# A change to a kernel

A Trainium2 kernel in raw Bass. Each change is traced through the code before it is run; then its result is given, and at the end why.

## The inputs

From the reference program:

~~~python
kernel_name = 'mk_seq_postln_d1_jaxref_r4_9fa705'
~~~

The reference program's inputs, by name, type and shape:

~~~text
L0_attn_x: float32 [8, 1024, 256]
L0_attn_w_qkv: float32 [768, 256]
L0_attn_b_qkv: float32 [768]
L0_attn_w_lepe: float32 [256, 1, 3]
L0_attn_b_lepe: float32 [256]
L0_ffn_k0: bool [512, 1024]
L0_ffn_k1: bool [1024, 1024]
L0_ffn_k2: bool [1024, 256]
L0_ffn_s0: float32 []
L0_ffn_s1: float32 []
L0_ffn_s2: float32 []
~~~

## The kernel

This version passes the check below. Parts that the changes do not touch are left out, as marked.

~~~python
from contextlib import ExitStack
import numpy as np
import concourse.bass as bass
from concourse import mybir
ALU = mybir.AluOpType
ACT = mybir.ActivationFunctionType
AXIS_XY = mybir.AxisListType.XY
AXIS_X = mybir.AxisListType.X
F32 = mybir.dt.float32
I32 = mybir.dt.int32
F16 = mybir.dt.float16
U8 = mybir.dt.uint8
P = 128
NB, N, C = 8, 1024, 256
H, D = 16, 16
F = 1024
T = N // P
KC = C // P
KF = F // P
PAIRS = H // 2
STEPS = NB * PAIRS * T
BATCH = PAIRS * T
RING = 4
LEAD = 4
BUFFERS = 3
PARTS = 2
ROWS = P // 2
STACK = 3 * D
LIMIT_SCALE = 2.0 ** 12
MAX_ONES = 2.0 ** 15
LIMIT_INPUT = 2.0 ** 14
LEAST_INPUT = 1e-20
EPS = 1e-5
H_SCALE = 2.0 ** 11
Y0_SCALE = 2.0 ** 6
Y1_SCALE = 2.0 ** -4
ELU_OPS, ROTATE_OPS, SPLIT_OPS = 4, 6, 6
SIDE_OPS = ELU_OPS + ROTATE_OPS + SPLIT_OPS
SCALE_OPS = (2, 5)
BOUND_OPS = (2, 3)
PART_OPS = 3 * KC
LEPE_OPS = 14
MAX_LOAD = 16 * 2 * PARTS
LN_OPS = T
LOAD = 16 * 8
O_ROWS_STEP, RECIPROCAL_STEP, MAX_ROWS_STEP = 2, 3, 5
Q_AT = 6
V_AT = {1: (46, 47, 48, 49)}
K_AT, SCALE_AT = {1: 22}, ({}, {1: 28})
STATS_AT = {**{6 + t // 2: (0, t) for t in range(0, T, 2)}, 27: (1, 4), 29: (1, 6), 59: (1, 0), 61: (1, 2)}
MOMENTS_AT = {10: 0, 31: 1}
NORMALISE_AT = ({13: 0, 14: 2, 15: 4, 16: 6}, {37 + t: t for t in range(T)})
COPY_V_AT = {3: (0, 1, 2, 3, 4, 7), 1: (7,), 5: (7,)}
WEIGHTS_AT = tuple(s for s in range(10, BATCH) if s % T in (1, 4, 5, 6, 7) and not 22 <= s <= 26)[:2 * KF + KF // 2]
INPUT_MAXIMA_AT, BOUND_AT = 55, 59
def k_at(c):
    return K_AT.get(c, 28)
def spacing(c):
    return 1 if c == 1 else 2
def v_at(c):
    return V_AT.get(c, (46, 51, 52, 53))
def scale_at(c, which):
    return SCALE_AT[which].get(c, (15, 40)[which])
def pieces_of(unit):
    return [(unit, part) for part in range(2 if unit[0] in ("L1", "L2") else 1)]
def proj_units(c, which):
    return [("proj", c, 2 * which + ct, half) for ct in range(2) for half in range(2)]
def hT_units(m, th):
    return [("hT", m, th, kc) for kc in range(KC)]
def hidden_units(layer, m, th, us=range(KF)):
    return [(layer, m, th, u) for u in us]
def out_units(m, th):
    return [("L2", m, th, i) for i in range(2)]
def v_units(c):
    return [("V", c, i) for i in range(4)]
START_UNITS = [*proj_units(0, 0), *proj_units(0, 1), ("scale", 0, 0), ("scale", 0, 1), *v_units(0),
               ("bound", 0), ("bound", 1)]
TAIL = NB - 1
WARM_UP = 14
LATE_UNITS = [("L1", TAIL - 1, 1, KF - 1), *out_units(TAIL - 1, 1)]
END_UNITS = [*LATE_UNITS, *hT_units(TAIL, 0), *hT_units(TAIL, 1),
             *hidden_units("L0", TAIL, 0), *hidden_units("L1", TAIL, 0), *hidden_units("L0", TAIL, 1),
             *out_units(TAIL, 0), *hidden_units("L1", TAIL, 1), *out_units(TAIL, 1)]
def dealt():
    at = {s: [] for s in range(STEPS)}
    def deal(step, units, a_step=1):
        for i, piece in enumerate(piece for u in units for piece in pieces_of(u)):
            at[step + i // a_step].append(piece)
    for c in range(1, NB):
        b = (c - 1) * BATCH
        for i, unit in enumerate(proj_units(c, 0)):
            deal(b + Q_AT + spacing(c) * i, [unit])
        deal(b + scale_at(c, 0), [("scale", c, 0)])
        for i, unit in enumerate(proj_units(c, 1)):
            deal(b + k_at(c) + spacing(c) * i, [unit])
        deal(b + scale_at(c, 1), [("scale", c, 1)])
        for step, unit in zip(v_at(c), v_units(c)):
            deal(b + step, [unit])
        if c + 1 < NB:
            deal(b + BOUND_AT, [("bound", c + 1)])
    for m in range(NB - 1):
        b = (m + 1) * BATCH
        deal(b + 19, hT_units(m, 0), 2)
        deal(b + 20, hT_units(m, 1), 2)
        deal(b + 22, hidden_units("L0", m, 0), 2)
        if m < TAIL - 1:
            deal(b + 26, hidden_units("L1", m, 0, range(1)))
            for i, piece in enumerate(piece for u in hidden_units("L1", m, 0, range(1, 3)) for piece in pieces_of(u)):
                at[b + 29 + 2 * i].append(piece)
            deal(b + 36, hidden_units("L1", m, 0, range(3, KF)))
            deal(b + 47, hidden_units("L0", m, 1), 2)
            deal(b + 54, out_units(m, 0))
            deal(b + 58, hidden_units("L1", m, 1, range(6)))
            for i, piece in enumerate(piece for u in hidden_units("L1", m, 1, range(6, KF)) for piece in pieces_of(u)):
                at[b + 71 + 2 * i].append(piece)
            deal(b + 79, out_units(m, 1))
        else:
            deal(b + 26, hidden_units("L1", m, 0))
            deal(b + 42, hidden_units("L0", m, 1), 2)
            deal(b + 46, out_units(m, 0))
            deal(b + 50, hidden_units("L1", m, 1, range(KF - 1)))
    for pieces in at.values():
        pieces.sort(key=lambda piece: piece[0][0] not in ("scale", "bound"))
    return at
DEALT = dealt()
def ends_unit(piece):
    return piece == pieces_of(piece[0])[-1]
def done_within(s):
    return [u for u, part in DEALT[s][:-1] if ends_unit((u, part))] if 0 <= s < STEPS else []
def done_behind(s):
    return [u for u, part in DEALT[s][-1:] if ends_unit((u, part))] if 0 <= s < STEPS else []
def own_units(s):
    n, kt = divmod(s, T)
    units = []
    if kt == O_ROWS_STEP and n > 0:
        units.append(("O rows", n - 1))
    if kt == MAX_ROWS_STEP and n + 1 < NB * PAIRS:
        units.append(("max rows", n + 1))
    return units
HIDDEN = ("hT", "L0", "L1")
READERS = {"S": ("scores", "scores"), "T": ("scores_T", "scores_T"), "proj": ("act", "act"),
           "hT": ("act", "dve"), "L0": ("act", "dve"), "L1": ("act", "dve"), "L2": ("dve", "dve"), "V": ("dve", "dve"),
           "O rows": ("act", "act"), "max rows": ("dve", "dve"), "scale": ("dve", "dve"), "bound": ("dve", "dve")}
def program_order():
    for u in START_UNITS:
        yield u, True, True, True
    for v in range(T + LEAD):
        if v == T + 1:
            yield ("max rows", 0), True, True, True
        for h in range(2):
            for half in range(2):
                yield ("S", v, h, half), True, True, True
    for s in range(STEPS + 1):
        for h in range(2):
            for half in range(2):
                if s + T + LEAD < STEPS:
                    yield ("S", s + T + LEAD, h, half), True, True, True
                if s < STEPS:
                    yield ("T", s, 1 - h, half), True, True, True
            if h == 0:
                for u in done_behind(s - 1):
                    yield u, False, False, True
                for u in own_units(s) if s < STEPS else ():
                    yield u, True, True, True
                for u, part in DEALT.get(s, ()):
                    ends = ends_unit((u, part))
                    yield u, part == 0, ends, ends and u not in done_behind(s)
            elif s > 0:
                yield PV, False, False, False
    for u in [("O rows", NB * PAIRS - 1), *END_UNITS]:
        yield u, True, True, True
PV = ("PV",)
WRITING = {"S": 0.25, "T": 0.25, "PV": 0.9, "O rows": 0.15, "max rows": 0.15, "scale": 0.1, "bound": 0.1}
DENSE_WRITING = 1.4
READING = {"scores": 0.62, "scores_T": 0.48, "act": 0.65, "dve": 0.65}
class Units:
    BANKS = 7
    def __init__(self, psum, full, free):
        self.psum, self.full, self.free = psum, full, free
        self.bank, self.before, self.nth_full, self.nth_free = {}, {}, {}, {}
        self.hi = {}
        full_count, free_count, user, waited = {}, {}, {}, {}
        pending, taken, free_at, engine_at, now = {}, set(), {}, {}, 0.0
        for u, takes, ends, read in program_order():
            if takes:
                self.bank[u] = min((bank for bank in range(self.BANKS) if bank not in taken),
                                   key=lambda bank: (free_at.get(bank, 0.0), bank))
                now = max(now, free_at.get(self.bank[u], 0.0))
                taken.add(self.bank[u])
                pending[u] = user.get(self.bank[u])
                user[self.bank[u]] = u
            if takes or ends or not read:
                now += WRITING.get(u[0], DENSE_WRITING)
            if ends:
                first, last = READERS[u[0]]
                full_count[first] = full_count.get(first, 0) + 1
                free_count[last] = free_count.get(last, 0) + 1
                self.nth_full[u], self.nth_free[u] = full_count[first], free_count[last]
                if u[0] in HIDDEN:
                    self.hi[u] = len(self.hi) + 1
            if read:
                done = now
                for reader in dict.fromkeys(READERS[u[0]]):
                    engine = "act" if reader in ("act", "scores_T") else "dve"
                    done = engine_at[engine] = max(done, engine_at.get(engine, 0.0)) + READING[reader]
                free_at[self.bank[u]] = done
                taken.remove(self.bank[u])
        for u, takes, ends, read in program_order():
            if takes:
                self.before[u] = None
                before = pending[u]
                if before is not None:
                    e, n = READERS[before[0]][1], self.nth_free[before]
                    if n > waited.get(e, 0):
                        self.before[u] = (e, n)
                        waited[e] = n
    def out(self, unit):
        return self.psum[:, self.bank[unit], :]
    def full_sem(self, unit):
        return self.full[READERS[unit[0]][0]]
    def free_sem(self, unit):
        return self.free[READERS[unit[0]][1]]
    def wait_free(self, eng, unit):
        if self.before[unit] is not None:
            e, n = self.before[unit]
            eng.wait_ge(self.free[e], n)
    def wait_full(self, eng, unit):
        eng.wait_ge(self.full_sem(unit), self.nth_full[unit])
    def wait_read(self, eng, unit):
        eng.wait_ge(self.free_sem(unit), self.nth_free[unit])
def wait(eng, sem, value):
    if value > 0:
        eng.wait_ge(sem, value)
def build(nc, x, xT, wT, b_qk, b_v, w_lepe, b_lepe, cos, sin, k0, k1, k2, s0, s1, s2, out):
    with ExitStack() as ctx:
        def sb(name, shape, dt):
            return ctx.enter_context(nc.sbuf_tensor(name, shape, dt))
        def sem(name):
            return ctx.enter_context(nc.semaphore(name))
        q_scratch = nc.dram_tensor("q_scratch", [NB, PARTS, 2, P, N], F16)
        k_scratch = nc.dram_tensor("k_scratch", [NB, PARTS, 2, P, N], F16)
# ... lines 242 to 250 left out
        w0 = sb("w0", [P, KC, F], F16)
        w1 = sb("w1", [P, KF, F], F16)
        w2 = sb("w2", [P, KF, C], F16)
        rope = sb("rope", [P, 2, N], F32)
        cos_sb, sin_sb = rope[:, 0], rope[:, 1]
        work = sb("work", [P, 4, N], F32)
        parts = sb("parts", [P, PARTS, N], F16)
        hT = sb("hT", [P, 2, KC, N], F16)
        h0T = sb("h0T", [P, 2, KF, N // 2], F16)
        h1T = sb("h1T", [P, 2, KF, N // 2], F16)
        o_sb = sb("o_sb", [P, 512], F32)
        lepe_rows = sb("lepe_rows", [P, 5, C], F32)
# ... lines 263 to 265 left out
        sums = sb("sums", [P, 2], F32)
# ... lines 267 to 298 left out
        def work_of(c, which):
            return work_k if which == 1 and c <= 1 else work[:]
        def rows_of(m):
            return rows[m % BUFFERS]
        def parts_of(t, n):
            return t[:].rearrange("p k n -> p (k n)").bitcast(F16).rearrange("p (k a n) -> p k a n", a=PARTS, n=n)
        x_staged = work[:, 0:KC]
        xT_parts, wT_parts = parts_of(xT_sb, N), parts_of(wT_sb, 3 * C)
        k0_u8 = stage0[:, 0:2 * KC * F].rearrange("p (k n) -> p k n", n=F)
        k2_u8 = stage0[:, 2 * KC * F:2 * KC * F + KF * C].rearrange("p (k n) -> p k n", n=C)
        k1_u8 = stage1[:, 0:KF * F].rearrange("p (k n) -> p k n", n=F)
        unit_banks = ctx.enter_context(nc.psum_tensor("unit_banks", [P, Units.BANKS, 512], F32))
        def bounds_done(c):
            return BOUND_OPS[0] + c * BOUND_OPS[1]
        o_bank = ctx.enter_context(nc.psum_tensor("o_bank", [P, 512], F32))
        unit_full = {"scores": sem("scores_full"), "scores_T": sem("scores_T_full"),
                     "act": sem("unit_full_for_act"), "dve": sem("unit_full_for_dve")}
        unit_free = {"scores": sem("scores_read"), "scores_T": sem("scores_T_read"),
                     "act": sem("unit_read_by_act"), "dve": sem("unit_read_by_dve")}
        w_q_loaded = sem("w_q_loaded")
        w_kv_loaded = sem("w_kv_loaded")
        bias_loaded = sem("bias_loaded")
        rows_loaded = sem("rows_loaded")
        start_hi = sem("start_hi")
        start_split = sem("start_split")
        start_rotated = sem("start_rotated")
        start_written = [sem(f"start_written_{i}") for i in range(2)]
        k_loaded = sem("k_loaded")
        s_loaded = sem("s_loaded")
        xT_loaded = sem("xT_loaded")
        x_loaded = sem("x_loaded")
        stack_loaded = [sem(f"stack_loaded{i}") for i in range(RING)]
        max_loaded = sem("max_loaded")
        edges_loaded = sem("edges_loaded")
        scratch_written = sem("scratch_written")
        out_stored = sem("out_stored")
        pool_setup = sem("pool_setup")
        dve_setup = sem("dve_setup")
        weights_ready = sem("weights_ready")
        max_joined = sem("max_joined")
        max_split = sem("max_split")
        sums_joined = sem("sums_joined")
        scale_made = sem("scale_made")
        in_max_taken = sem("in_max_taken")
        in_bound_joined = sem("in_bound_joined")
        bound_made = sem("bound_made")
        w_parts_made = sem("w_parts_made")
        x_parts_made = sem("x_parts_made")
        exp_scale_taken = sem("exp_scale_taken")
        pv_done = sem("pv_done")
        o_copied = sem("o_copied")
        v_copied = sem("v_copied")
        reciprocal_done = sem("reciprocal_done")
        attn_written = sem("attn_written")
        sum_ready = sem("sum_ready")
        lepe_done = sem("lepe_done")
        elu_done = sem("elu_done")
        split_done = sem("split_done")
        ln_stats = [sem(f"ln_stats{i}") for i in range(2)]
        ln_moments_made = [sem(f"ln_moments_made{i}") for i in range(2)]
        ln_powered = [sem(f"ln_powered{i}") for i in range(2)]
        ln_scale = [sem(f"ln_scale{i}") for i in range(2)]
        ln_done = [sem(f"ln_done{i}") for i in range(2)]
        tail_done = [sem(f"tail_normalised_by_dve{i}") for i in range(2)]
        hi_ready = sem("hi_ready")
        units = Units(unit_banks, unit_full, unit_free)
        block = ctx.enter_context(nc.Block())
        q_rows = q_scratch.ap().rearrange("b t c (i h) n -> b (t c i) (h n)", h=H)
        k_rows = k_scratch.ap().rearrange("b t c (i h) n -> b (t c i) (h n)", h=H)
        def rotate(combine, w, step):
            step(combine(w[:, 1], w[:, 2], sin_sb, ALU.mult))
            step(combine(w[:, 3], w[:, 0], cos_sb, ALU.mult))
            step(combine(w[:, 3], w[:, 3], w[:, 1], ALU.subtract))
            step(combine(w[:, 1], w[:, 0], sin_sb, ALU.mult))
            step(combine(w[:, 2], w[:, 2], cos_sb, ALU.mult))
            step(combine(w[:, 1], w[:, 1], w[:, 2], ALU.add))
        def pair_of_attn(n):
            j = n % PAIRS
            return attn[:, :, 2 * D * j:2 * D * (j + 1)].rearrange("p t (h d) -> p t h d", d=D)
        def o_of_pair(n):
            return o_rows_sb[:, n % 2].rearrange("p (g c) -> p g c", c=32)[:, :, 0:D]\
                .rearrange("p (t h) d -> p t h d", h=2)
        def rden_of_pair():
            return rden[:].rearrange("p (t h) -> p t h", h=2).unsqueeze(3).to_broadcast([P, T, 2, D])
        @block.sync
        def _(sp):
            def load_q_stack(n):
                b, j, r = n // PAIRS, n % PAIRS, n % RING
                for h in range(2):
                    cols = slice((2 * j + h) * N, (2 * j + h + 1) * N)
                    hi, lo_end, row = slice(0, D), 2 * D, h * ROWS
                    sp.dma_start(q_stack[row:row + lo_end, r], q_rows[b, 0:lo_end, cols]).then_inc(stack_loaded[r], 16)
                    sp.dma_start(q_stack[row + lo_end:row + STACK, r], q_rows[b, hi, cols]).then_inc(stack_loaded[r], 16)
            def load_k_stack(n):
                b, j, r = n // PAIRS, n % PAIRS, n % RING
                for h in range(2):
                    cols = slice((2 * j + h) * N, (2 * j + h + 1) * N)
                    hi, lo_end, row = slice(0, D), 2 * D, h * ROWS
                    sp.dma_start(k_stack[row:row + D, r], k_rows[b, hi, cols]).then_inc(stack_loaded[r], 16)
                    sp.dma_start(k_stack[row + D:row + STACK, r], k_rows[b, 0:lo_end, cols])\
                      .then_inc(stack_loaded[r], 16)
            def load_max(n):
                units.wait_read(sp, ("max rows", n))
                for h in range(2):
                    for p in range(PARTS):
                        row = h * ROWS + STACK + p
                        sp.dma_start(q_stack[row:row + 1, n % RING].rearrange("o (t q) -> o t q", q=P),
                                     max_rows[h * T:(h + 1) * T, p, :]).then_inc(max_loaded, 16)
            def load_edges(c):
                units.wait_read(sp, ("V", c, 3))
                sp.dma_start(v_ext[1:P, 0, :], v_ext[0:P - 1, T, :]).then_inc(edges_loaded, 16)
                sp.dma_start(v_ext[0:P - 1, T + 1, :], v_ext[1:P, 1, :]).then_inc(edges_loaded, 16)
            def load_freed_stack(n):
                if n + RING < NB * PAIRS:
                    units.wait_full(sp, ("T", n * T + T - 1, 0, 1))
                    wait(sp, scratch_written, (n + RING) // PAIRS * 64)
                    load_q_stack(n + RING)
                    load_k_stack(n + RING)
            def store_out(m):
                sp.wait_ge(ln_done[1], (m + 1) * T)
                sp.dma_start(out[m], rows_of(m)[:]).then_inc(out_stored, 16)
            def store_tiles(first, end, by_act, by_dve):
                sp.wait_ge(ln_done[1], (NB - 1) * T + by_act)
                wait(sp, tail_done[1], by_dve)
                sp.dma_start(out[NB - 1][:, first:end], rows_of(NB - 1)[:, first:end]).then_inc(out_stored, 16)
            sp.dma_start(wT_sb[:, :, 0:2 * P], wT[:, :, 0:2 * P]).then_inc(w_q_loaded, 16)
            sp.dma_start(xT_sb[:], xT[0]).then_inc(xT_loaded, 16)
            sp.dma_start(bias_qk[:], b_qk).then_inc(bias_loaded, 16)
            sp.dma_start(wT_sb[:, :, 2 * P:], wT[:, :, 2 * P:]).then_inc(w_kv_loaded, 16)
            for i, s in enumerate((s0, s1, s2)):
                sp.dma_start(s_in[:, i:i + 1], s.partition_broadcast(P)).then_inc(s_loaded, 16)
            sp.dma_start(rope[:, 0], cos).then_inc(rows_loaded, 16)
# ... lines 431 to 437 left out
            sp.dma_start(k2_u8, k2.rearrange("(k p) n -> p k n", p=P)).then_inc(k_loaded, 16)
            for i, half in enumerate((parts[:], parts_b)):
                sp.wait_ge(start_split, i + 1)
                sp.dma_start(q_scratch.ap()[0, :, i].rearrange("t p n -> p t n"), half).then_inc(start_written[i], 16)
# ... lines 442 to 473 left out
            sp.wait_ge(out_stored, 16 * (NB + 2))
        @block.tensor
        def _(pe):
            def scores(v, h, half):
                r, t, row = v // T % RING, v % T, h * ROWS
                unit = ("S", v, h, half)
                units.wait_free(pe, unit)
                nc.tensor.matmul(units.out(unit), q_stack[row:row + STACK, r, t * P:(t + 1) * P],
                                 k_stack[row:row + STACK, r, half * 512:(half + 1) * 512],
                                 start=True, stop=True).then_inc(units.full_sem(unit), 1)
            def scores_T(s, h, half):
                r, kt = s // T % RING, s % T
                row, end = h * ROWS, h * ROWS + STACK + PARTS
                unit = ("T", s, h, half)
                units.wait_free(pe, unit)
                nc.tensor.matmul(units.out(unit), k_stack[row:end, r, kt * P:(kt + 1) * P],
                                 q_stack[row:end, r, half * 512:(half + 1) * 512],
                                 start=True, stop=True).then_inc(units.full_sem(unit), 1)
            def scores_both(s, h):
                for half in range(2):
                    if s + T + LEAD < STEPS:
                        scores(s + T + LEAD, h, half)
                    scores_T(s, 1 - h, half)
            def head_bounds(unit):
                _, c, w = unit
                pe.wait_ge(dve_setup, 3)
                pe.wait_ge(sums_joined, 2 * c + w + 1)
                units.wait_free(pe, unit)
                bank, total = units.out(unit), sums[:, w:w + 1]
                nc.tensor.matmul(bank[:, 0:1], same_head[:], total, start=True, stop=True, skip_group_check=True)
                nc.tensor.matmul(bank[:, 1:1 + H], total.to_broadcast([P, P]), head_mask[:], start=True, stop=True,
                                 skip_group_check=True).then_inc(units.full_sem(unit), 1)
            def weighted_v(s, half):
                n, kt = divmod(s, T)
                if kt == 0 and half == 0:
                    pe.wait_ge(v_copied, n + 1)
                    wait(pe, o_copied, n)
                units.wait_read(pe, ("T", s, 0, half))
                for parity in range(2):
                    for h in range(2):
                        g = 2 * parity + h
                        p = probs[:, 2 * (kt % 2) + h, half * 512:(half + 1) * 512].rearrange("p (b f q) -> p b f q", f=2, q=P)
                        o = o_bank[32 * g:32 * g + 32, half * 256:(half + 1) * 256].rearrange("p (b q) -> p b q", q=P)
                        done = nc.tensor.matmul(o, v_pair[:, n % RING, kt, h, :], p[:, :, parity, :],
                                                start=kt == 0 and half == 0, stop=kt == T - 1, skip_group_check=True)
                done.then_inc(pv_done, 1)
            def max_rows_T(unit):
                pe.wait_ge(max_joined, unit[1] + 1)
                units.wait_free(pe, unit)
                nc.tensor.transpose(units.out(unit)[0:2 * T, 0:P], max_both[:], ident[:]).then_inc(units.full_sem(unit), 1)
            def o_rows(unit):
                pe.wait_ge(o_copied, unit[1] + 1)
                units.wait_free(pe, unit)
                for blk in range(4):
                    done = nc.tensor.transpose(units.out(unit)[:, blk * P:(blk + 1) * P],
                                               o_sb[:, blk * P:(blk + 1) * P], ident[:])
                done.then_inc(units.full_sem(unit), 1)
            def products(c, out, w, x, kc, w_moving=False):
                if c == 0:
                    terms = [(wT_sb[:, kc, w], xT_sb[:, kc, x])]
                else:
                    terms = [(wT_parts[:, kc, a, w], xT_parts[:, kc, b, x]) for a, b in ((0, 0), (0, 1), (1, 0))]
                for i, (ws, xs) in enumerate(terms):
                    kept, moved = (xs, ws) if w_moving else (ws, xs)
                    done = nc.tensor.matmul(out, kept, moved, start=kc == 0 and i == 0,
                                            stop=kc == KC - 1 and i == len(terms) - 1)
                return done
            def project(unit):
                _, c, ct, half = unit
                if c == 0:
                    pe.wait_ge(xT_loaded, 16)
                elif ct % 2 == 0 and half == 0:
                    pe.wait_ge(w_parts_made, PART_OPS)
                    pe.wait_ge(x_parts_made, c * PART_OPS)
# ... lines 548 to 550 left out
                for kc in range(KC):
                    done = products(c, units.out(unit), slice(ct * P, (ct + 1) * P), slice(half * 512, (half + 1) * 512), kc)
                done.then_inc(units.full_sem(unit), 1)
            def project_v(unit):
                _, c, i = unit
                units.wait_free(pe, unit)
                for t in range(2):
                    col = (2 * i + t) * P
                    for kc in range(KC):
                        done = products(c, units.out(unit)[:, t * C:(t + 1) * C], slice(2 * C, 3 * C), slice(col, col + P),
                                        kc, w_moving=True)
                done.then_inc(units.full_sem(unit), 1)
            def input_bound(unit):
                _, c = unit
                pe.wait_ge(in_bound_joined, c + 1)
                units.wait_free(pe, unit)
                nc.tensor.matmul(units.out(unit)[:, 0:1], in_bound[:, min(c, 1):min(c, 1) + 1].to_broadcast([P, P]),
                                 ln_consts[:, 0, 3:4], start=True, stop=True).then_inc(units.full_sem(unit), 1)
            def transpose_h(unit):
                _, m, th, kc = unit
                if m == TAIL and th == 1:
                    pe.wait_ge(tail_done[0], T // 2)
                else:
                    pe.wait_ge(ln_done[0], m * T + T // 2 * (th + 1))
                units.wait_free(pe, unit)
                for t in range(4):
                    done = nc.tensor.transpose(units.out(unit)[:, t * P:(t + 1) * P],
                                               rows_of(m)[:, 4 * th + t, kc * P:(kc + 1) * P], ident[:])
                done.then_inc(units.full_sem(unit), 1)
            def hidden(unit, part):
                layer, m, th, u = unit
                tiles = KC if layer == "L0" else KF
                if part == 0:
                    units.wait_free(pe, unit)
                    if u == 0 and layer == "L0":
                        units.wait_read(pe, ("hT", m, th, KC - 1))
                for k in range(tiles) if layer == "L0" else range(4 * part, 4 * part + 4):
                    if u == 0 and layer == "L1":
                        units.wait_read(pe, ("L0", m, th, k))
                    for i in range(2):
                        if layer == "L0":
                            w, a = w0[:, k, u * P:(u + 1) * P], hT[:, i, k, th * 512:(th + 1) * 512]
                        else:
                            w, a = w1[:, k, u * P:(u + 1) * P], h0T[:, i, k, :]
                        done = nc.tensor.matmul(units.out(unit), w, a, start=k == 0 and i == 0,
                                                stop=k == tiles - 1 and i == 1)
                if k == tiles - 1:
                    done.then_inc(units.full_sem(unit), 1)
            def ffn_out(unit, t):
                _, m, th, i = unit
                if t == 0:
                    units.wait_free(pe, unit)
                for k in range(KF):
                    if t == 0 and i == 0:
                        units.wait_read(pe, ("L1", m, th, k))
                    for a in range(2):
                        done = nc.tensor.matmul(units.out(unit)[:, t * C:(t + 1) * C],
                                                h1T[:, a, k, (2 * i + t) * P:(2 * i + t + 1) * P],
                                                w2[:, k, :], start=k == 0 and a == 0, stop=k == KF - 1 and a == 1)
                if t == 1:
                    done.then_inc(units.full_sem(unit), 1)
            def dense(unit, part):
                if unit[0] == "proj":
                    project(unit)
                elif unit[0] == "V":
                    project_v(unit)
                elif unit[0] == "scale":
                    head_bounds(unit)
                elif unit[0] == "bound":
                    input_bound(unit)
                elif unit[0] == "hT":
                    transpose_h(unit)
                elif unit[0] == "L2":
                    ffn_out(unit, part)
                else:
                    hidden(unit, part)
            def wait_stack(v):
                if v < STEPS and v % T == 0:
                    pe.wait_ge(stack_loaded[v // T % RING], (v // T // RING + 1) * LOAD)
            pe.wait_ge(pool_setup, 4)
            for _ in range(WARM_UP):
                nc.tensor.transpose(o_bank[:, 0:P], ident[:], ident[:])
            pe.wait_ge(w_q_loaded, 16)
            for unit in START_UNITS:
                dense(unit, 0)
            for v in range(T + LEAD):
                wait_stack(v)
                if v == T + 1:
                    max_rows_T(("max rows", 0))
                for h in range(2):
                    for half in range(2):
                        scores(v, h, half)
            for s in range(STEPS):
                n, kt = divmod(s, T)
                if kt == 0:
                    pe.wait_ge(max_loaded, (n + 1) * MAX_LOAD)
                wait_stack(s + T + LEAD)
                scores_both(s, 0)
                for unit in own_units(s):
                    if unit[0] == "O rows":
                        o_rows(unit)
                    else:
                        max_rows_T(unit)
                for unit, part in DEALT[s]:
                    dense(unit, part)
                if s > 0 and not DEALT[s]:
                    weighted_v(s - 1, 0)
                    if kt == 0:
                        weighted_v(s - 1, 1)
                scores_both(s, 1)
                if s > 0 and DEALT[s]:
                    weighted_v(s - 1, 0)
                    weighted_v(s - 1, 1)
                elif s > 0 and kt > 0:
                    weighted_v(s - 1, 1)
            for half in range(2):
                weighted_v(STEPS - 1, half)
            o_rows(("O rows", NB * PAIRS - 1))
            for unit in END_UNITS:
                for _, part in pieces_of(unit):
                    dense(unit, part)
        @block.scalar
        def _(act):
            def exp_probs(s, h, half):
                n, kt = divmod(s, T)
                unit = ("T", s, h, half)
                units.wait_full(act, unit)
                if h == 1:
                    wait(act, pv_done, 2 * (s - 2) + half + 1)
                nc.scalar.activation(probs[:, 2 * (kt % 2) + h, half * 512:(half + 1) * 512], units.out(unit), ACT.Exp,
                                     scale=exp_regs[2 * (n % PAIRS) + h]).then_inc(units.free_sem(unit), 1)
            def copy_o(n):
                act.wait_ge(pv_done, 2 * (n + 1) * T)
                nc.scalar.activation(o_sb[:], o_bank[:], ACT.Copy).then_inc(o_copied, 1)
            def copy_o_rows(n):
                unit = ("O rows", n)
                units.wait_full(act, unit)
                wait(act, attn_written, n - 1)
                nc.scalar.activation(o_rows_sb[:, n % 2], units.out(unit), ACT.Copy).then_inc(units.free_sem(unit), 1)
            def copy_v(n):
                j = n % PAIRS
                if j == 0:
                    units.wait_read(act, ("V", n // PAIRS, 3))
                wait(act, pv_done, 2 * (n - RING + 1) * T)
                nc.scalar.activation(v_pair[:, n % RING, :, :, 0:D],
                                     v_ext[:, 1:T + 1, 2 * D * j:2 * D * (j + 1)]
                                     .rearrange("p t (h d) -> p t h d", d=D), ACT.Copy).then_inc(v_copied, 1)
            def elu_inputs(unit):
# ... lines 699 to 701 left out
                if ct % 2 == 0 and half == 0:
                    if c == 1:
                        act.wait_ge(start_split, 4)
                    elif c > 1:
                        act.wait_ge(split_done, (2 * (c - 1) + which) * SIDE_OPS)
                exp_out, relu_out = (work_of(c, which)[:, 2 * (ct % 2) + i, half * 512:(half + 1) * 512] for i in range(2))
# ... lines 708 to 715 left out
            exp_regs = [act.alloc_register(f"exp_scale_{h}") for h in range(H)]
            def load_exp_scales(c, first, end):
                if first == 0:
                    units.wait_read(act, ("scale", c, 1))
                for h in range(first, end):
                    done = act.reg_load(exp_regs[h], exp_scales[0:1, h:h + 1].bitcast(I32))
                if end == H:
                    done.then_inc(exp_scale_taken, 1)
            def high_part(unit):
                units.wait_full(act, unit)
                if unit[0] == "hT":
                    _, m, th, kc = unit
                    done = nc.scalar.activation(hT[:, 0, kc, th * 512:(th + 1) * 512], units.out(unit), ACT.Copy,
                                                scale=H_SCALE)
                else:
                    dst = h0T if unit[0] == "L0" else h1T
                    done = nc.scalar.activation(dst[:, 0, unit[3], :], units.out(unit), ACT.Relu)
                done.then_inc(hi_ready, 1)
            def weights(i):
                if i == 0:
                    act.wait_ge(weights_ready, 12)
                if i < 2 * KF:
                    k, cols = i // 2, slice(i % 2 * 512, (i % 2 + 1) * 512)
                    nc.scalar.activation(w1[:, k, cols], k1_u8[:, k, cols], ACT.Identity, bias=s_work[:, 2:3],
                                         scale=s_work[:, 1:2])
                else:
                    k = slice(2 * (i - 2 * KF), 2 * (i - 2 * KF) + 2)
                    nc.scalar.activation(w2[:, k], k2_u8[:, k], ACT.Copy, bias=-1.0, scale=2.0)
            def normalise(m, which, t):
                if t == 0:
                    act.wait_ge(ln_scale[which], m + 1)
                elif (m, which, t) == (NB - 1, 1, T // 2):
                    act.wait_ge(ln_scale[which], m + 2)
                elif (m, which, t) == (NB - 1, 1, T // 2 + 2):
                    act.wait_ge(ln_scale[which], m + 3)
                r = rows_of(m)
                nc.scalar.activation(r[:, t, :], r[:, t, :], ACT.Identity, bias=shift[:, which, t:t + 1],
                                     scale=rstd[:, which, t:t + 1]).then_inc(ln_done[which], 1)
            act.wait_ge(bias_loaded, 16)
            for unit in START_UNITS:
                if unit[0] == "proj":
                    elu_inputs(unit)
            for which, w in enumerate((work[:], work_of(0, 1))):
                act.wait_ge(scale_made, SCALE_OPS[which])
                for c, (src, dst) in enumerate(((w[:, 3], parts[:]), (w[:, 1], parts_b))):
                    act.wait_ge(start_rotated, 6 * which + 3 + 3 * c)
                    if which == 1:
# ... lines 763 to 825 left out
        def _(dve):
            freed = []
            def free(unit, done):
                freed.append(unit)
                done.then_inc(units.free_sem(unit), 1)
            def row_max(v, h, half):
                unit, t = ("S", v, h, half), v % T
                units.wait_full(dve, unit)
                nc.vector.reduce_max(maxima[:, v // T % 2, h * T + t, half:half + 1], units.out(unit), AXIS_X)\
                  .then_inc(units.free_sem(unit), 1)
            def join_maxima(n):
                units.wait_read(dve, ("S", n * T + T - 1, 1, 1))
                nc.vector.reduce_max(max_both[:], maxima[:, n % 2], AXIS_X).then_inc(max_joined, 1)
            def reciprocal_o(n):
                units.wait_read(dve, ("O rows", n))
                wait(dve, attn_written, n)
                o = o_rows_sb[:, n % 2].rearrange("p (g c) -> p g c", c=32)
                nc.vector.reciprocal(rden[:], o[:, :, D]).then_inc(reciprocal_done, 1)
            def split_max_rows(n):
                unit = ("max rows", n)
                units.wait_full(dve, unit)
                wait(dve, max_loaded, n * MAX_LOAD)
                m = units.out(unit)[0:2 * T, 0:P]
                nc.vector.tensor_scalar(max_rows[:, 0], m, -1.0 / MAX_ONES, None, ALU.mult).then_inc(max_split, 1)
                dve.wait_ge(max_split, n + 1)
                free(unit, nc.vector.scalar_tensor_tensor(max_rows[:, 1], m, -1.0 / MAX_ONES, max_rows[:, 0], ALU.mult,
                                                          ALU.subtract))
            def elu(c, ct):
                units.wait_read(dve, ("proj", c, ct, 1))
                w, col = work_of(c, ct // 2), 2 * (ct % 2)
                nc.vector.scalar_tensor_tensor(w[:, col], w[:, col], 1.0, w[:, col + 1], ALU.min, ALU.add)\
                  .then_inc(elu_done, 1)
            def join_sums(c, w):
                units.wait_read(dve, ("proj", c, 2 * w + 1, 1))
                nc.vector.reduce_sum(sums[:, w:w + 1], relu_sum[:, 2 * w:2 * w + 2, :], AXIS_XY).then_inc(sums_joined, 1)
# ... lines 861 to 883 left out
            def low_part(unit):
                dve.wait_ge(hi_ready, units.hi[unit])
                s = units.out(unit)
                if unit[0] == "hT":
                    _, m, th, kc = unit
                    hi, lo = (hT[:, i, kc, th * 512:(th + 1) * 512] for i in range(2))
                    free(unit, nc.vector.scalar_tensor_tensor(lo, s, H_SCALE, hi, ALU.mult, ALU.subtract))
                else:
                    dst, u = h0T if unit[0] == "L0" else h1T, unit[3]
                    free(unit, nc.vector.scalar_tensor_tensor(dst[:, 1, u, :], s, 0.0, dst[:, 0, u, :], ALU.max,
                                                              ALU.subtract))
# ... lines 895 to 907 left out
            def input_max(c, i):
                if i == 0:
                    dve.wait_ge(xT_loaded, (c + 1) * 16)
                half = slice(i % 2 * 512, (i % 2 + 1) * 512)
                nc.vector.reduce_max(in_max[:, i:i + 1], x_staged[:, i // 2, half], AXIS_X, apply_absolute_value=True)\
                  .then_inc(in_max_taken, 1)
                if i == 3:
                    dve.wait_ge(in_max_taken, 4 * c)
                    nc.vector.reduce_max(in_bound[:, 1:2], in_max[:], AXIS_X).then_inc(in_bound_joined, 1)
            def weight_max():
                dve.wait_ge(w_q_loaded, 16)
                dve.wait_ge(w_kv_loaded, 16)
                nc.vector.reduce_max(in_bound[:, 0:1], wT_sb[:], AXIS_XY, apply_absolute_value=True).then_inc(in_bound_joined, 1)
            def make_bound(unit):
                _, c = unit
# ... lines 923 to 936 left out
            def ffn_residual(unit):
                _, m, th, i = unit
                units.wait_full(dve, unit)
                t = 4 * th + 2 * i
                h = rows_of(m)[:, t:t + 2, :]
                free(unit, nc.vector.scalar_tensor_tensor(h, units.out(unit).rearrange("p (t c) -> p t c", c=C),
                                                          out_scale, h, ALU.mult, ALU.add))
            def dense(unit):
                if unit[0] == "V":
                    v_out(unit)
                elif unit[0] == "L2":
                    ffn_residual(unit)
                elif unit[0] == "scale":
                    make_scale(unit)
                elif unit[0] == "bound":
                    make_bound(unit)
                elif unit[0] in HIDDEN:
                    low_part(unit)
            def ln_stats_of(m, which, t):
                nc.vector.bn_stats(stats[:, which, t, :], rows_of(m)[:, t, :]).then_inc(ln_stats[which], 1)
            def ln_moments(m, which, first=0, end=T):
                dve.wait_ge(ln_stats[which], m * LN_OPS + end)
                for t in range(first, end):
                    nc.vector.bn_aggr(moments[:, which, t, :], stats[:, which, t, :]).then_inc(ln_moments_made[which], 1)
            def low_start(which, w):
                scale = in_scale[:, which:which + 1]
                for c, (src, dst) in enumerate(((w[:, 3], parts[:]), (w[:, 1], parts_b))):
                    dve.wait_ge(start_hi, 2 * which + c + 1)
                    nc.vector.scalar_tensor_tensor(dst[:, 1], src, scale, dst[:, 0], ALU.mult, ALU.subtract)\
                      .then_inc(start_split, 1)
# ... lines 967 to 975 left out
            def then(ins):
                steps[0] += 1
                ins.then_inc(weights_ready, 1)
                dve.wait_ge(weights_ready, steps[0])
            def first_weights(kc):
                if kc == 0:
                    dve.wait_ge(k_loaded, 3 * 16)
                then(nc.vector.tensor_tensor(w0[:, kc], k0_u8[:, kc], k0_u8[:, KC + kc], ALU.subtract))
# ... lines 984 to 1001 left out
            def rotated(ins):
                ops[0] += 1
                ins.then_inc(start_rotated, 1)
                if ops[0] in (2, 4):
                    elu(0, 1 + ops[0] // 2)
                if ops[0] == 4:
                    join_sums(0, 1)
                dve.wait_ge(start_rotated, ops[0])
# ... lines 1010 to 1081 left out
            def tiles(half):
                return range(half * T // 2, (half + 1) * T // 2)
            def normalise(which, t):
                nc.vector.tensor_scalar(r[:, t, :], r[:, t, :], rstd[:, which, t:t + 1], shift[:, which, t:t + 1],
                                        ALU.mult, ALU.add).then_inc(tail_done[which], 1)
# ... lines 1087 to 1128 left out
        def _(pool):
            combine = nc.gpsimd.tensor_tensor
            sides = [0]
            def side_step(ins):
                sides[0] += 1
                ins.then_inc(split_done, 1)
                pool.wait_ge(split_done, sides[0])
            def elu(c, which):
                w = work_of(c, which)
                for i in range(2):
                    units.wait_read(pool, ("proj", c, 2 * which + i, 1))
                    side_step(nc.gpsimd.tensor_scalar(w[:, 2 * i], w[:, 2 * i], 1.0, None, ALU.min))
                    side_step(combine(w[:, 2 * i], w[:, 2 * i], w[:, 2 * i + 1], ALU.add))
            def rotate_side(c, which):
                rotate(combine, work_of(c, which), side_step)
            def split(c, which):
# ... lines 1145 to 1149 left out
                for i, (o, rest) in enumerate(((w[:, 3], w[:, 0]), (w[:, 1], w[:, 0]))):
# ... lines 1151 to 1154 left out
                    pool.dma_start(scratch.ap()[c, :, i].rearrange("t p n -> p t n"), parts[:])\
                        .then_inc(scratch_written, 16)
            def split_parts(tiles, parts, scale, n, made, first):
                one, w = ln_consts[:, 0, 3:4], lepe_tmp[:].rearrange("p t c -> p (t c)")[:, 0:n]
                steps = [step for kc in range(KC)
                         for step in ((w, tiles[:, kc], scale.to_broadcast([P, n]), ALU.mult),
                                      (parts[:, kc, 0], w, one.to_broadcast([P, n]), ALU.mult),
                                      (parts[:, kc, 1], w, parts[:, kc, 0], ALU.subtract))]
                for i, (o, a, b, op) in enumerate(steps):
                    combine(o, a, b, op).then_inc(made, 1)
                    pool.wait_ge(made, first + i + 1)
            def split_x(c):
                pool.wait_ge(bound_made, bounds_done(c))
                units.wait_full(pool, ("V", c - 1, 3))
                split_parts(x_staged, xT_parts, part_scale[:, 1:2], N, x_parts_made, (c - 1) * PART_OPS)
            def split_w():
                pool.wait_ge(bound_made, bounds_done(0))
                units.wait_full(pool, START_UNITS[-1])
                split_parts(wT_sb, wT_parts, part_scale[:, 0:1], 3 * C, w_parts_made, 0)
            def normalise_o(n):
                units.wait_read(pool, ("O rows", n))
                pool.wait_ge(reciprocal_done, n + 1)
                if n % PAIRS == 0:
                    wait(pool, sum_ready, n // PAIRS)
                combine(pair_of_attn(n), o_of_pair(n), rden_of_pair(), ALU.mult).then_inc(attn_written, 1)
            def lepe(b, first, end):
                if first == 0:
                    pool.wait_ge(x_loaded, b * 16 + 16)
# ... lines 1183 to 1197 left out
            def add_attention(m):
                pool.wait_ge(attn_written, (m + 1) * PAIRS)
                r = rows_of(m)
                combine(r[:], attn[:], r[:], ALU.add).then_inc(sum_ready, 1)
            def ln_scales(m, which, first=0, end=T):
                tiles = slice(first, end)
                pool.wait_ge(ln_moments_made[which], m * T + end)
# ... lines 1205 to 1215 left out
            def load_x(b):
                wait(pool, out_stored, (b - BUFFERS + 1) * 16)
                pool.dma_start(rows_of(b)[:], x[b]).then_inc(x_loaded, 16)
# ... lines 1219 to 1282 left out
def kernel(**inputs):
# ... lines 1284 to 1314 left out
    for name, a in arrays.items():
        a = np.ascontiguousarray(a)
        fed[f"in_{name}"] = a
        aps[name] = nc.dram_tensor(f"in_{name}", list(a.shape), mybir.dt.from_np(a.dtype), kind="ExternalInput").ap()
    aps["out"] = nc.dram_tensor("out_0", [NB, P, T, C], F32, kind="ExternalOutput").ap()
# ... lines 1320 to 1323 left out
~~~

## The check

Each version is built for the chip and then run in the instruction-level simulator with its race detector on. The run must end, and the outputs must be finite and agree with the reference within bounds. A version can fail by a data race, a semaphore race, a deadlock, NaN or inf, wrong values, a read of memory that it has not written, or a refusal by the build. The simulator fills memory that was never written with NaN and refuses most reads of bytes that still belong to an earlier tile.

## Change 1, to the kernel above

~~~diff
--- before.py
+++ after.py
@@ -61,7 +61,14 @@
     return V_AT.get(c, (46, 51, 52, 53))
 def scale_at(c, which):
     return SCALE_AT[which].get(c, (15, 40)[which])
+def in_pair(unit):
+    return unit[0] == "L1" and unit[1] < NB - 1 and not (unit[1:3] == (NB - 2, 1) and unit[3] >= KF - 2)
+def units_of(piece):
+    unit = piece[0]
+    return [unit, unit[:3] + (unit[3] + 1,)] if in_pair(unit) else [unit]
 def pieces_of(unit):
+    if in_pair(unit):
+        return [(unit, part) for part in range(4)] if unit[3] % 2 == 0 else []
     return [(unit, part) for part in range(2 if unit[0] in ("L1", "L2") else 1)]
 def proj_units(c, which):
     return [("proj", c, 2 * which + ct, half) for ct in range(2) for half in range(2)]
@@ -86,6 +93,9 @@
     def deal(step, units, a_step=1):
         for i, piece in enumerate(piece for u in units for piece in pieces_of(u)):
             at[step + i // a_step].append(piece)
+    def deal_at(b, places, units):
+        for place, piece in zip(places, (piece for u in units for piece in pieces_of(u))):
+            at[b + place].append(piece)
     for c in range(1, NB):
         b = (c - 1) * BATCH
         for i, unit in enumerate(proj_units(c, 0)):
@@ -104,15 +114,10 @@
         deal(b + 20, hT_units(m, 1), 2)
         deal(b + 22, hidden_units("L0", m, 0), 2)
         if m < TAIL - 1:
-            deal(b + 26, hidden_units("L1", m, 0, range(1)))
-            for i, piece in enumerate(piece for u in hidden_units("L1", m, 0, range(1, 3)) for piece in pieces_of(u)):
-                at[b + 29 + 2 * i].append(piece)
-            deal(b + 36, hidden_units("L1", m, 0, range(3, KF)))
+            deal_at(b, (26, 27, 29, 31, 33, *range(35, 46)), hidden_units("L1", m, 0))
             deal(b + 47, hidden_units("L0", m, 1), 2)
             deal(b + 54, out_units(m, 0))
-            deal(b + 58, hidden_units("L1", m, 1, range(6)))
-            for i, piece in enumerate(piece for u in hidden_units("L1", m, 1, range(6, KF)) for piece in pieces_of(u)):
-                at[b + 71 + 2 * i].append(piece)
+            deal_at(b, (*range(58, 70), 71, 73, 75, 77), hidden_units("L1", m, 1))
             deal(b + 79, out_units(m, 1))
         else:
             deal(b + 26, hidden_units("L1", m, 0))
@@ -126,9 +131,9 @@
 def ends_unit(piece):
     return piece == pieces_of(piece[0])[-1]
 def done_within(s):
-    return [u for u, part in DEALT[s][:-1] if ends_unit((u, part))] if 0 <= s < STEPS else []
+    return [u for piece in DEALT[s][:-1] if ends_unit(piece) for u in units_of(piece)] if 0 <= s < STEPS else []
 def done_behind(s):
-    return [u for u, part in DEALT[s][-1:] if ends_unit((u, part))] if 0 <= s < STEPS else []
+    return [u for piece in DEALT[s][-1:] if ends_unit(piece) for u in units_of(piece)] if 0 <= s < STEPS else []
 def own_units(s):
     n, kt = divmod(s, T)
     units = []
@@ -162,16 +167,16 @@
                     yield u, False, False, True
                 for u in own_units(s) if s < STEPS else ():
                     yield u, True, True, True
-                for u, part in DEALT.get(s, ()):
-                    ends = ends_unit((u, part))
-                    yield u, part == 0, ends, ends and u not in done_behind(s)
+                for piece in DEALT.get(s, ()):
+                    for u in units_of(piece):
+                        yield u, piece[1] == 0, ends_unit(piece), ends_unit(piece) and u not in done_behind(s)
             elif s > 0:
                 yield PV, False, False, False
     for u in [("O rows", NB * PAIRS - 1), *END_UNITS]:
         yield u, True, True, True
 PV = ("PV",)
 WRITING = {"S": 0.25, "T": 0.25, "PV": 0.9, "O rows": 0.15, "max rows": 0.15, "scale": 0.1, "bound": 0.1}
-DENSE_WRITING = 1.4
+DENSE_WRITING, SHARED_WRITING = 1.4, 0.9
 READING = {"scores": 0.62, "scores_T": 0.48, "act": 0.65, "dve": 0.65}
 class Units:
     BANKS = 7
@@ -190,12 +195,14 @@
                 pending[u] = user.get(self.bank[u])
                 user[self.bank[u]] = u
             if takes or ends or not read:
-                now += WRITING.get(u[0], DENSE_WRITING)
+                now += WRITING.get(u[0], SHARED_WRITING if in_pair(u) else DENSE_WRITING)
             if ends:
                 first, last = READERS[u[0]]
                 full_count[first] = full_count.get(first, 0) + 1
                 free_count[last] = free_count.get(last, 0) + 1
                 self.nth_full[u], self.nth_free[u] = full_count[first], free_count[last]
+                if in_pair(u) and u[3] % 2 == 1:
+                    self.nth_full[u[:3] + (u[3] - 1,)] = self.nth_full[u]
                 if u[0] in HIDDEN:
                     self.hi[u] = len(self.hi) + 1
             if read:
@@ -596,6 +603,24 @@
                                                 stop=k == tiles - 1 and i == 1)
                 if k == tiles - 1:
                     done.then_inc(units.full_sem(unit), 1)
+            def hidden_pair(first, second, part):
+                _, m, th, u = first
+                phase, quarter = divmod(part, 2)
+                if part == 0:
+                    units.wait_free(pe, first)
+                    units.wait_free(pe, second)
+                for k in range(4 * quarter, 4 * quarter + 4):
+                    if u == 0 and phase == 0:
+                        units.wait_read(pe, ("L0", m, th, k))
+                    for i in range(2):
+                        for side in range(2):
+                            unit = second if side != phase else first
+                            r = slice(ROWS * side, ROWS * (side + 1))
+                            done = nc.tensor.matmul(units.out(unit), w1[r, k, unit[3] * P:(unit[3] + 1) * P], h0T[r, i, k, :],
+                                                    start=phase == 0 and k == 0 and i == 0,
+                                                    stop=phase == 1 and k == KF - 1 and i == 1, skip_group_check=True)
+                            if phase == 1 and k == KF - 1 and i == 1:
+                                done.then_inc(units.full_sem(unit), 1)
             def ffn_out(unit, t):
                 _, m, th, i = unit
                 if t == 0:
@@ -622,6 +647,8 @@
                     transpose_h(unit)
                 elif unit[0] == "L2":
                     ffn_out(unit, part)
+                elif in_pair(unit):
+                    hidden_pair(*units_of((unit, part)), part)
                 else:
                     hidden(unit, part)
             def wait_stack(v):
~~~

### Trace

**1. Hunks in order.**
- `in_pair`, `units_of`, `pieces_of`: L1 units u and u+1 become one list of four pieces held under the even unit. The odd unit has no pieces of its own. Excluded are m = 7 and units 6, 7 of (6, 1).
- `deal_at` and the L1 dealing: steps of the pieces.
- `done_within`, `done_behind`, `program_order`: each piece expands to both units, which changes bank choice.
- `SHARED_WRITING`: a planning time only.
- `Units.__init__`: `nth_full` of the even unit is raised to the odd unit's.
- `hidden_pair`: 64-row matmuls into two banks, reading `w1` and `h0T`, incrementing `unit_full["act"]`.
- `dense`: dispatch.

**2. Are all pieces dealt?** For m < 6, th = 0, the places `(26, 27, 29, 31, 33, *range(35, 46))` number 5 + 11 = 16, and four pairs give 4·4 = 16 pieces. For th = 1, `range(58, 70)` gives 12 and 71, 73, 75, 77 give 4, again 16, so `zip` drops nothing. For m = 6, th = 0, 16 pieces go to 26..41, and L0 of th = 1 starts at 42. For (6, 1), units 0..6 give 3·4 + 2 = 14 pieces at 50..63. With b = 448 the last step is 511 = STEPS − 1. Unit 7 is in `LATE_UNITS`, is not paired, and goes through `hidden` with two parts. m = 7 is unpaired throughout. Every unit is computed once.

**3. Is the contraction complete?** `unit = second if side != phase else first`.
- Phase 0: side 0 (rows 0–63) goes to first, side 1 (rows 64–127) to second.
- Phase 1: side 0 goes to second, side 1 to first.

`phase, quarter = divmod(part, 2)`: parts 0 and 1 cover k 0–3 and 4–7 in phase 0, parts 2 and 3 the same in phase 1. Each bank therefore receives 8 k × 2 i × 2 row halves, each product once. The weight columns use `unit[3]`, the actual target's, so u = 2 uses columns 256–383 and u = 3 uses 384–511. The sum is right apart from fp32 ordering.

**4. Accumulation flags.** `start=phase == 0 and k == 0 and i == 0` is true once for each side, hence once for each bank, and those are different banks. Output is 128 partitions × 512 fp32, one 2 KiB bank. The Trainium skill's PSUM page says a first matmul clears the bits of its own bank only. Both units stay in `taken` until after the pair's last piece, so no other group enters either bank between parts. Stop is true on the last product of each bank.

**5. Operand legality.** `w1[r, k, ...]` is 64 × 128 and `h0T[r, i, k, :]` is 64 × 512, both starting at partition 0 or both at 64, both F16. The stationary and moving row ranges agree. Legal.

**6. Do two row tiles write one bank at once?** The PSUM page warns that writes from different row tiles into one bank collide. Inside a phase the two tiles alternate between two banks, and a given bank sees only one tile. The danger is the turn of phase: part 1 ends with tile 64 into second, and part 2 opens with tile 0 into second. If adjacent, these would overlap. They are never in one step: parts 1 and 2 of the first pair are at 27 and 29, of the second at 35 and 36, and for m = 6 at 27 and 28. After the pieces of step s the PE issues `scores_both(s, 1)`, `weighted_v(s - 1, 0)`, `weighted_v(s - 1, 1)` and then `scores_both(s + 1, 0)`. `weighted_v` contracts over all 128 partitions of `probs`, so it needs both row groups and follows the tile-64 matmul through them; the TensorE page has matmuls finish in program order. The turn is separated by that full-row work.

**7. Full counts.** The last trip of part 3 increments for second on side 0, then for first on side 1. By number, the counting gives first n and second n+1. Would first's reader at n start while first's last product runs? `self.nth_full[u[:3] + (u[3] - 1,)] = self.nth_full[u]` raises first to n+1, so both readers wait for both increments. Only the PE increments this semaphore, and completion is in order. Closed.

**8. Reader order and free counts.** `program_order` yields first then second for each piece; at the end `hi` becomes j, j+1 and `nth_free` f, f+1. `done_within` and `done_behind` list first then second too. `high_part` increments `hi_ready` in turn, `low_part` waits on `units.hi[unit]` and frees in turn. The loops calling them are partly left out; the lists feeding them agree with the count.

**9. Bank takes and deadlock.** Part 0 yields first then second with `takes`, and `hidden_pair` calls `wait_free(pe, first)` then `wait_free(pe, second)`: the same order as the `waited` bookkeeping. A pair holds 2 of 7 banks over several steps. A proj left for `done_behind` adds one; S and T are taken and released in their own yield. `min` never meets an empty set. When a pair ends step s, it is released in step s+1 after the h = 0 scores, so the scores before that cannot take its banks, and no PE wait asks for a read ahead of the reader's place. No cycle appears in the printed order.

**10. Reads of `h0T` and `w1`.** For u = 0, phase 0, `units.wait_read(pe, ("L0", m, th, k))` covers k 0–3 in part 0 and 4–7 in part 1, before the first matmul on that k. DVE's free comes after it writes the low half and has waited for ACT's high half. Later parts follow in PE order. ACT writes `w1` in steps from 12 to 39, before the first L0 high part at block step 22 of the next batch, and the same L0 wait carries that order through ACT and DVE.

**11. Reuse of `h0T` and `h1T`.** L0 (m, 1) overwrites `h0T` from step 47 on; the last L1 (m, 0) piece is at 45 and earlier on the PE, and the L0 full count comes after it. For m = 6 it is 41 against 42. For `h1T`, L2 (m, 0) occupies 54–57 and the first L1 (m, 1) pair ends at 61; for m = 6, 46–49 against 53. L2 waits `("L1", m, th, k)` for each k, and `nth_free` exists for odd units too. L1 (m, 1) ends at 77, before L2 at 79.

**12. Weighing.** No certain or possible fault came out of the places traced. The riskiest access is the second bank passing from row tile 64 to row tile 0 between parts 1 and 2; the one-piece-a-step places with `weighted_v(s - 1, 0)` between close it. The early full count is closed by the raised `nth_full`. The forecast is a pass, with the residual risk in the left-out reader loops.

Verdict before the run: it passes the check (chance of passing: 85 in 100).

### Result

The version failed with a data race.

~~~text
PsumBankConflict: PSUM bank conflict (core 0): PE WRITE(unit_banks) and the earlier PE WRITE(unit_banks) both use PSUM bank 1, partitions 0-31, and nothing orders them: the earlier instruction is PE instruction #13964 and engine PE is only synchronized with PE instructions through #13947. PSUM collision: two Tensor Engine matmuls from different row tiles (stationary operands at SBUF partitions 64 and 0, tiling mode 64x128) write the same PSUM bank quadrant (partitions 0-127 and 0-127) without ordering. The PE array runs different row tiles of one tiling mode concurrently; on trn2 this is NRT error 1004 (PSUM_COLLISION) at 4 or more fp32 columns per matmul and silently wrong sums at 1-2 columns.
Prior Instruction I-21345 :  PE Matmult out=[dt.float32@unit_banks_set+512:[[3584, 128], [1, 512]]] in=[dt.float16@h0T_set+531968:[[8192, 64], [1, 512]], dt.float16@w1_set+531840:[[8192, 64], [1, 128]]] start_tensor_calc=False stop_tensor_calc=False tile_size=(64, 128) tile_position=(64, 0) 
Current Instruction I-21365 :  PE Matmult out=[dt.float32@unit_banks_set+512:[[3584, 128], [1, 512]]] in=[dt.float16@h0T_set:[[8192, 64], [1, 512]], dt.float16@w1_set+384:[[8192, 64], [1, 128]]] start_tensor_calc=False stop_tensor_calc=False tile_size=(64, 128) tile_position=(0, 0) 
~~~

## Trying a fix

The message names two PE writes of bank 1. The earlier reads `h0T` at partition 64 with i = 1, k = 7, and `w1` column 7·1024 + 384: the last product of part 1, into unit 3. The current one reads `w1` at 384 from partition 0: k = 0 of part 2, same unit. `unit = second if side != phase else first` makes that turn. Step 6 saw it, but took intervening full-row matmuls for ordering. PE's synchronisation reaches #13947, short of #13964; `weighted_v(s - 1, half)` waits only for readers of the previous step's scores. This repair makes PE wait for completion of phase 0. Increments on both last products cover both banks; a wait at part 2 covers every pair, whatever steps it is dealt to.

~~~diff
--- before.py
+++ after.py
@@ -369,4 +369,5 @@
         tail_done = [sem(f"tail_normalised_by_dve{i}") for i in range(2)]
         hi_ready = sem("hi_ready")
+        pair_turned = sem("pair_turned")
         units = Units(unit_banks, unit_full, unit_free)
         block = ctx.enter_context(nc.Block())
@@ -604,4 +605,5 @@
                 if k == tiles - 1:
                     done.then_inc(units.full_sem(unit), 1)
+            turns = [0]
             def hidden_pair(first, second, part):
                 _, m, th, u = first
@@ -610,4 +612,7 @@
                     units.wait_free(pe, first)
                     units.wait_free(pe, second)
+                if part == 2:
+                    turns[0] += 2
+                    pe.wait_ge(pair_turned, turns[0])
                 for k in range(4 * quarter, 4 * quarter + 4):
                     if u == 0 and phase == 0:
@@ -620,6 +625,6 @@
                                                     start=phase == 0 and k == 0 and i == 0,
                                                     stop=phase == 1 and k == KF - 1 and i == 1, skip_group_check=True)
-                            if phase == 1 and k == KF - 1 and i == 1:
-                                done.then_inc(units.full_sem(unit), 1)
+                            if k == KF - 1 and i == 1:
+                                done.then_inc(units.full_sem(unit) if phase == 1 else pair_turned, 1)
             def ffn_out(unit, t):
                 _, m, th, i = unit
~~~

Part 1 ends with one increment for each bank, and part 2 waits for both, so either bank passes to the other row tile only after its earlier writes are complete. Pairs run one after another: 48 + 7 = 55 pairs give a last count of 110. Only PE increments `pair_turned`, always before the wait that counts it, so no deadlock arises. One semaphore is added. A fault in the reader loops, partly left out, could still show. Chance of passing: 88 in 100.

The patched version passed the check.

The run confirms that the completion wait before part 2 clears the conflict; the patched version was not run on a chip. It cures the fault and keeps the pairing, giving up any overlap of the two phases at the turn. Whether one of its two increments would have been enough was not tried. The try's "waits only for readers" is too narrow: at `kt == 0 and half == 0`, `weighted_v` also waits on `v_copied` and `o_copied`.

## Why change 1 failed

The deciding rule is the message's and that of the Trainium skill's PSUM page: software must order writes from two row tiles into one bank. The rule that matmuls finish in program order does not stand in for that.

Unsynchronized row tiles can collide on a chip by the PSUM page. Here scores and `weighted_v` matmuls lie between, and whether they suffice on a chip was not run.

Before the change `hidden` used all 128 rows, so no L1 unit changed row tile inside its bank. The scores matmuls do write these banks from row tiles at partitions 0 and 64, but each of those units is a single matmul, and `wait_free` guards the passing of a bank between units.

The trace in hindsight. Step 6 went wrong. It found the exact turn, "tile 64 into second, and part 2 opens with tile 0 into second", then closed it with "The turn is separated by that full-row work".

The printed code showed the gap. `hidden_pair` has `wait_free` only in part 0 and an L0 `wait_read` only for u = 0 in phase 0; nothing waits on phase 0's own matmuls. Its only increments come at the end of phase 1. The places 35 and 36, which the step itself named for the second pair, are adjacent steps. The `weighted_v` between them waits on reads of the previous step's T units, which came before part 1's matmuls. Which reads the `wait_free` calls of the scores matmuls between them wait for depends on the computed bank choice; the message shows that at the turn it reports no wait in between covered part 1's last product.

Step 12 repeated the error. The 16 pieces of step 2 and the raised `nth_full` of step 7 hold. The patched version leaves both as they were.

To carry over. When matmuls from different row tiles of one tiling mode write the same quadrant of one PSUM bank, look for a wait or an explicit drain that covers the completion of the old row tile's last write, directly or through other waits, before the first write of the new one; program order and other matmuls in between did not count here.
